# A change to a kernel

A Trainium2 kernel in raw Bass. Each change is traced through the code before it is run; then its result is given, and at the end why.

## The inputs

From the reference program:

~~~python
kernel_name = 'mk_macaron_d1_jaxref_r4_bab598'
_drawn_inputs = setup_inputs
def setup_inputs(seed: int=0):
    np.random.seed(seed)
    _w = jnp.asarray
    def _L0_attn_setup():
        import jax, jax.numpy as jnp
        import numpy as np
        import math
        HIDDEN = 512
        NUM_HEADS = 16
        HEAD_SIZE = HIDDEN // NUM_HEADS
        BATCH = 2
        SEQ = 512
        key = jax.random.key(seed)
        k_x, k_wq, k_bq, k_wo, k_bo = jax.random.split(key, 5)
        scale_in = 1.0 / math.sqrt(HIDDEN)
        return {'x': jax.random.normal(k_x, (BATCH, SEQ, HIDDEN), dtype=jnp.float32), 'Wqkv': jax.random.normal(k_wq, (HIDDEN, 3 * HIDDEN), dtype=jnp.float32) * scale_in, 'bqkv': jax.random.normal(k_bq, (3 * HIDDEN,), dtype=jnp.float32) * 0.01, 'Wo': jax.random.normal(k_wo, (HIDDEN, HIDDEN), dtype=jnp.float32) * scale_in, 'bo': jax.random.normal(k_bo, (HIDDEN,), dtype=jnp.float32) * 0.01}
    _L0_attn_in = _L0_attn_setup()
    def _L0_ffn_setup():
        import jax, jax.numpy as jnp
        import numpy as np
        B, S, D_IN, D_OUT = (4, 512, 512, 512)
        EPS = 1e-10
        key = jax.random.key(seed)
        kx, kw, kb = jax.random.split(key, 3)
        x = jax.random.normal(kx, (B, S, D_IN), dtype=jnp.float32)
        weight = jax.random.normal(kw, (D_OUT, D_IN), dtype=jnp.float32) * 0.02
        bias = jax.random.normal(kb, (D_OUT,), dtype=jnp.float32) * 0.02
        return {'x': x, 'weight': weight, 'bias': bias}
    _L0_ffn_in = _L0_ffn_setup()
    _d = {'L0_attn_x': _L0_attn_in['x'], 'L0_attn_Wqkv': _L0_attn_in['Wqkv'], 'L0_attn_bqkv': _L0_attn_in['bqkv'], 'L0_attn_Wo': _L0_attn_in['Wo'], 'L0_attn_bo': _L0_attn_in['bo'], 'L0_ffn_weight': _L0_ffn_in['weight'], 'L0_ffn_bias': _L0_ffn_in['bias']}
    _x0 = _d['L0_attn_x']
    _d['L0_attn_x'] = jax.random.normal(jax.random.fold_in(jax.random.key(seed), 1), (4, 1024, 512), dtype=_x0.dtype)
    del _x0
    return _d
def setup_inputs(seed=0):
    import zlib
    import numpy as np
    out = dict(_drawn_inputs(seed))
    spreads = {}
    factors = {'L0_attn_bqkv': 5.845, 'L0_attn_bo': 5.996}
    for name, (base, spread) in spreads.items():
        noise = np.random.default_rng([zlib.crc32(name.encode()), seed]).standard_normal(out[name].shape)
        drawn = base * np.exp(spread * noise) if base else spread * noise
        out[name] = jnp.asarray(drawn.astype(out[name].dtype))
    for name, factor in factors.items():
        out[name] = (out[name] * factor).astype(out[name].dtype)
    return out
~~~

## The kernel

This version passes the check below. Parts that the changes do not touch are left out, as marked.

~~~python
# ... lines 1 to 3 stand in the diff
F32 = mybir.dt.float32
F32R = mybir.dt.float32r
BF16 = mybir.dt.bfloat16
ALU = mybir.AluOpType
ACT = mybir.ActivationFunctionType
AX = mybir.AxisListType.X
P = 128
B, S, D = 4, 1024, 512
HEADS, HD = 16, 32
TILES = S // P
KC = D // P
GROUPS = HEADS // 4
CW = 512
CHUNKS = S // CW
QPC = CW // P
SCALE = float(HD) ** -0.5
# ... lines 20 to 22 left out
BIG = 3e38
HI, LO = 0, 1
K_, Q_ = 0, 1
W_COLUMN = {K_: D, Q_: 0}
KEYS = [[(0,), (1,), (2, 3)], [(0,), (1,), (2,), (3,), (4,), (5,), (6, 7)]]
QUERIES = [[(0, (0, 1)), (0, (2,)), (0, (3,))],
           [(0, (0,)), (0, (1,)), (0, (2,)), (0, (3,)), (1, (0, 1)), (1, (2,)), (1, (3,))]]
CHUNK_STEPS = [len(k) for k in KEYS]
STEPS = sum(CHUNK_STEPS)
NSTEP = STEPS * GROUPS
# ... lines 33 to 35 left out
VG = GROUPS - 1
HALF = CW // 2
def step_of(i):
    return (0, KEYS[0][i]) if i < CHUNK_STEPS[0] else (1, KEYS[1][i - CHUNK_STEPS[0]])
def first_query(c, kb):
    return max(0, P * kb - CW * c)
def diagonal(i):
    c, keys = step_of(i)
    return keys[0] >= QPC * c
def live(i):
    c, keys = step_of(i)
    return first_query(c, keys[0]) if len(keys) == 1 else P
DIAGONALS = [i for i in range(STEPS) if diagonal(i)]
def maxima(b, g, c):
    return [("A", b, g, c, kc, tiles) for kc, tiles in QUERIES[c]]
def pieces(b, g):
# ... lines 52 to 99 stand in the diff
    "P | A",
# ... lines 101 to 167 stand in the diff
    "T3.5 O.7",
    "T3.6 F2.4",
    "T3.7 F2.5",
# ... lines 171 to 202 left out
class Slot:
    def __init__(self, b, step, row, rows):
        self.b, self.step, self.row = b, step, row
# ... lines 206 to 218 stand in the diff
        out = []
        for word in text.split():
            if word in nxt:
# ... lines 222 to 226 left out
            of = ended if kind in ("O", "T3", "F2", "X3") else values if kind == "V" else b + 1
            if kind in ("LV", "LO"):
                of = b
# ... lines 230 to 238 left out
    for b in range(B):
# ... lines 240 to 243 left out
        for n, text in enumerate(texts):
            ended = b if b == B - 1 and n >= STEPS * VG else b - 1
            values = b if b == 0 and n < STEPS else b + 1
            slots.append(Slot(b, n, None, rows(text, b, ended, values)))
    slots += [Slot(B, None, q, rows(text, B, B - 1, B)) for q, text in enumerate(TAIL_ROWS)]
    return slots
# ... lines 250 to 260 stand in the diff
OUTPUTS = [u for u in USES if u[0] == "O"]
# ... lines 262 to 267 stand in the diff
    assert small == sorted(small, reverse=True)
SETUP_USES = 6
# ... lines 270 to 275 stand in the diff
class Banks:
    def __init__(self):
        self.of, self.held, self.full, self.freed = {}, {}, {}, {}
        holder, at, full, freed = [None] * RING, 0, 0, 0
# ... lines 280 to 287 left out
        def use(u):
            nonlocal full, freed
            take(u, 4 if u[0] == "A" else 1)
# ... lines 291 to 297 stand in the diff
            use(("setup", k))
        for s in SLOTS:
            if s.step is not None:
# ... lines 301 to 304 left out
def macaron_kernel(nc, x, wqkv, bqkv, wo, bo, wf, bf, out):
    with ExitStack() as ctx:
        def sb(name, shape, dt=F32):
            return ctx.enter_context(nc.sbuf_tensor(name, shape, dt))
        def sem(name):
            return ctx.enter_context(nc.semaphore(name))
# ... lines 311 to 316 left out
        hn = sb("hn", [P, 2, D])
        v = sb("v", [P, TILES, D])
        vx = sb("vx", [P, TILES, P])
# ... lines 320 to 334 stand in the diff
        small = sb("small", [P, 8])
        asum = sb("asum", [P, KC])
        st6 = sb("st6", [P, 3, 2, 6])
        mv = sb("mv", [P, 3, TILES, 2])
        ve = sb("ve", [P, 3, TILES])
# ... lines 340 to 350 stand in the diff
        accv = bank[7]
        ring_full, ring_free, v_done = sem("ring_full"), sem("ring_free"), sem("v_done")
# ... lines 353 to 362 stand in the diff
        w_raw = [sem(f"w_raw{n}") for n in range(RAW)]
        w_kept = [sem(f"w_kept{n}") for n in range(len(WEIGHTS))]
        wqk_in, wv_in, wo_in = [sem(f"wqk_in{j}") for j in range(2)], sem("wv_in"), sem("wo_in")
        st_done = [sem(f"st_done{n}") for n in range(3)]
        mv_done = [sem(f"mv_done{n}") for n in range(3)]
        ve_done = [sem(f"ve_done{n}") for n in range(3)]
        rs_done = [sem(f"rs_done{n}") for n in range(3)]
        hn_done = sem("hn_done")
        xb_done = [sem(f"xb_done{n}") for n in range(3)]
        mcol_done = sem("mcol_done")
        x_in = [sem(f"x_in{t}") for t in range(NX)]
        x_out = [sem(f"x_out{t}") for t in range(NX)]
        mrow_in = [sem(f"mrow_in{c}") for c in range(CHUNKS)]
# ... lines 376 to 379 left out
        def full(u):
            return BANKS.full[u]
        def freed(u, i=0):
            return BANKS.freed[u] + i + 1
        def psum(u, i=0):
            return bank[BANKS.of[u][i]][:, :]
        def split(u):
            return SPLIT[u] + 1
        def block_at(u, h=3, j=None):
            return COUNTED[u] + h * len(u[5]) + (len(u[5]) if j is None else j + 1)
        def block_tiles(u):
            _, b, g, c, kc, tiles = u
            return [(j, r, HALF * j, CW if kc < c else P * (r + 1), 0 if kc < c else CW - P * r)
                    for j, r in enumerate(tiles)]
        def tile(b, t):
            return b * TILES + t + 1
        def group(b, g):
# ... lines 397 to 402 stand in the diff
            return bqk[:, KC * (j == K_) + g:KC * (j == K_) + g + 1]
        def xw(kind, b, t):
            return ("X1" if kind in ("T1", "F1", "T2", "X1") else "X3", b, t)
# ... lines 406 to 415 left out
        def ended(u):
            return (group(u[1], u[2]) - 1) * CHUNKS + u[3]
        def before(b, g):
            return (b, g - 1) if g else (b - 1, GROUPS - 1)
        def query_piece(b, g, c):
            return qT[:, (group(b, g) * CHUNKS + c) % 3, :, :]
        def chunk(b, n):
            return o[:, (b * NCH + n) % NO, :]
        def output_runs(u):
            _, b, t = u
# ... lines 426 to 464 left out
        def _(sp):
# ... lines 466 to 471 left out
                sp.dma_start(x_tile(w), (x if kind == "X1" else xscr)[b, P * t:P * t + P, :])\
# ... lines 473 to 495 left out
            def keep(n):
                sp.wait_ge(w_split, n + 1)
                sp.dma_start(wscr[n], home(WEIGHTS[n]).bitcast(F32)).then_inc(w_kept[n], 16)
            def load_qk(u):
                _, b, g, j, _ = u
# ... lines 501 to 503 left out
                sp.wait_ge(w_kept[n], 16)
                sp.wait_ge(ring_full, full(u))
                sp.dma_start(wqk[:, j, :, :, :].rearrange("p l k n -> p l (k n)").bitcast(F32), wscr[n])\
# ... lines 507 to 524 stand in the diff
                    load_x(w)
                elif kind == "LO":
                    sp.wait_ge(ring_full, full(("V", b, TILES - 1)))
                    for g in range(KC):
                        sp.wait_ge(w_kept[WAT["WO", g]], 16)
                        sp.dma_start(wvo[:, :, g, :].bitcast(F32), wscr[WAT["WO", g]]).then_inc(wo_in, 16)
                elif kind == "LV":
                    sp.wait_ge(ring_full, full(("O", b - 1, TILES - 1)))
                    for k in range(KC):
                        sp.wait_ge(w_kept[WAT["WV", k]], 16)
                        sp.dma_start(wvo[:, :, k, :].bitcast(F32), wscr[WAT["WV", k]]).then_inc(wv_in, 16)
# ... lines 536 to 544 left out
            for k, s in enumerate(SLOTS):
# ... lines 546 to 554 left out
                        load_raw(n + RAW)
                for w in s.loads:
                    load(w)
# ... lines 558 to 565 stand in the diff
                if u[0] == "F2":
                    store(u)
            for n in range(NX):
                sp.wait_ge(x_out[n], 16 * len(XLOADS[n::NX]))
        @block.gpsimd
        def _(pool):
            nc.gpsimd.memset(ident[:, :], 0.0).then_inc(set_pool, 1)
            nc.gpsimd.memset(mask[:, :], 0.0).then_inc(set_pool, 1)
            nc.gpsimd.memset(ones[:, :], 1.0).then_inc(set_pool, 1)
            nc.gpsimd.memset(small[:, 4:5], -0.5).then_inc(set_pool, 1)
            pool.wait_ge(set_pool, 4)
            nc.gpsimd.affine_select(out=ident[:, :], in_=ident[:, :], compare_op=ALU.not_equal, fill=1.0, base=0,
                                    pattern=[[-1, P]], channel_multiplier=1).then_inc(set_pool, 1)
            nc.gpsimd.affine_select(out=mask[:, CW:CW + P], in_=mask[:, CW:CW + P], compare_op=ALU.is_ge, fill=NEG,
                                    base=0, pattern=[[-1, P]], channel_multiplier=1).then_inc(set_pool, 1)
# ... lines 581 to 593 stand in the diff
                nc.gpsimd.tensor_tensor(to[:, LO, :], raw(n), to[:, HI, :].bitcast(F32), ALU.subtract).then_inc(w_split, 1)
            def rsqrt(b, l, t):
                pool.wait_ge(mv_done[l], tile(b, t))
# ... lines 597 to 601 left out
            def add_bias(u):
                kind, b, t = u
                l = int(kind[1]) - 1
                to = x_tile(xw(kind, b, t))
                pool.wait_ge(hn_done, TURN[u] + 1)
# ... lines 607 to 612 stand in the diff
                pool.wait_ge(o_hi, OUTPUTS.index(u) + 1)
                for g, n, of in output_runs(u):
                    i = nc.gpsimd.tensor_tensor(to[:, LO, g:g + n, :], of, to[:, HI, g:g + n, :].bitcast(F32), ALU.subtract)
# ... lines 616 to 628 left out
            nc.gpsimd.tensor_scalar(hb[:, :], hb[:, :], 0.5, 0.0, ALU.mult, ALU.add).then_inc(set_hb, 1)
            pool.wait_ge(set_hb, 1)
            for k, s in enumerate(SLOTS):
                after = SLOTS[k + 1] if k + 1 < len(SLOTS) else None
                if k and SLOTS[k - 1].step is not None:
                    residual_rsqrt(SLOTS[k - 1])
# ... lines 635 to 647 stand in the diff
                for u in NORMALISED[k]:
                    add_bias(u)
                if s.step is None:
# ... lines 651 to 654 left out
        def _(dve):
# ... lines 656 to 659 left out
            def thresholds():
                of = psum(SUM)[:, 0:1]
# ... lines 662 to 703 left out
            def low(u, dst, src, hi, first=None):
                dve.wait_ge(hi_done, split(u))
                if first is None:
                    i = nc.vector.tensor_tensor(dst, src, hi.bitcast(F32), ALU.subtract)
                else:
                    i = nc.vector.scalar_tensor_tensor(dst, src, first[0], hi.bitcast(F32), first[1], ALU.subtract)
                i.then_inc(ring_free, 1)
            def residual(u, l):
                kind, b, t = u
                dve.wait_ge(ring_full, full(u))
                to = x_tile(xw(kind, b, t))
                if l == 1:
                    dve.wait_ge(*loaded(xw(kind, b, t)))
                    nc.vector.tensor_tensor(to, psum(u), to, ALU.add).then_inc(ring_free, 1)
                else:
                    dve.wait_ge(xb_done[l], tile(b, t))
                    nc.vector.scalar_tensor_tensor(to, psum(u), small[:, 5:6], to, ALU.mult, ALU.add).then_inc(ring_free, 1)
            def maximum(u):
# ... lines 722 to 762 stand in the diff
                    maximum(u)
                elif kind == "P":
# ... lines 765 to 775 stand in the diff
                    at = slice(P * u[2], P * u[2] + P)
                    low(u, hT[:, LO, :, at], blocks(u), hT[:, HI, :, at])
                elif kind in ("T1", "T3"):
                    to = split_tile(taker(u))
# ... lines 780 to 785 left out
            for k, s in enumerate(SLOTS):
                if k == 0:
                    for u in NORMALISED[0]:
                        normal(u)
                    feedforward_weights()
# ... lines 791 to 801 stand in the diff
                for u in s.uses():
                    if u not in PRODUCTS:
# ... lines 804 to 817 left out
        def _(act):
# ... lines 819 to 822 left out
            for n in range(KC):
                nc.scalar.activation(o[:, 0, P * n:P * n + P], ones[:, :], ACT.Identity, scale=0.0,
                                     bias=bqk[:, 2 * KC + n:2 * KC + n + 1]).then_inc(set_act, 1)
            for n in BY_ACT:
                act.wait_ge(ring_full, full(TURNED[n]))
                nc.scalar.activation(wfT[:, n, :], psum(TURNED[n]), ACT.Identity).then_inc(set_wfT, 1)
            def high(u):
                kind, b = u[0], u[1]
                act.wait_ge(ring_full, full(u))
                if kind == "P":
                    _, b, g, j, c = u
# ... lines 834 to 845 stand in the diff
                    at = HAT[taker(u)]
                    if at >= 2:
                        act.wait_ge(ring_full, full(HEAVY[at - 2]))
                    i = nc.scalar.activation(split_tile(taker(u))[:, HI, :, :], blocks(u), ACT.Identity)
                i.then_inc(hi_done, 1)
            def keep_values(u):
                _, b, t = u
                act.wait_ge(ring_full, full(u))
                if b and t == 0:
                    act.wait_ge(value_done, step(b - 1, STEPS * VG))
                parts = v_parts(b)
# ... lines 857 to 865 stand in the diff
                elif at == NO - RAW - 2 * (KEPT - 1):
                    for w in range(DIRECT, len(WEIGHTS)):
# ... lines 868 to 885 stand in the diff
                    act.wait_ge(w_kept[n - KEPT], 16)
                nc.scalar.activation(home(WEIGHTS[n])[:, HI, :], raw(n), ACT.Identity).then_inc(w_hi, 1)
            def high_output(u):
                _, b, t = u
                at = HAT[u]
                if at >= 2:
                    act.wait_ge(ring_full, full(HEAVY[at - 2]))
                act.wait_ge(ring_free, freed(("C", b, GROUPS - 1, t // QPC)))
                for g, n, of in output_runs(u):
                    i = nc.scalar.activation(split_tile(u)[:, HI, g:g + n, :], of, ACT.Identity)
                i.then_inc(o_hi, 1)
# ... lines 897 to 927 stand in the diff
                    elif u[0] == "V":
                        keep_values(u)
# ... lines 930 to 932 left out
        def _(pe):
            def bank_free(u, i=0):
                if BANKS.held[u][i] is None:
                    return
                w, n = BANKS.held[u][i]
                if w in [TURNED[n] for n in BY_ACT]:
                    pe.wait_ge(set_wfT, BY_ACT.index(TURNED.index(w)) + 1)
                elif w[0] == "S":
                    pe.wait_ge(s_exp, 4 * step(w[1], w[2]) + n + 1)
                elif w[0] == "V":
# ... lines 943 to 948 stand in the diff
            for n in range(KC):
                pe.wait_ge(set_sum, n + 1)
                m = nc.tensor.matmul(psum(SUM)[:, 0:1], ones[:, :], asum[:, n:n + 1], start=(n == 0), stop=(n == KC - 1))
            m.then_inc(ring_full, 1)
# ... lines 953 to 970 left out
            def use(u):
# ... lines 972 to 1005 left out
                elif kind == "P":
                    _, b, g, j, c = u
                    if g == 0:
                        pe.wait_ge(ring_free, freed(("T2", b, QPC * c + QPC - 1)))
                    if b or g:
                        pe.wait_ge(wqk_in[j], 16 * (group(b, g) - 1))
# ... lines 1012 to 1014 left out
                elif kind == "A":
                    _, b, g, c, kc, _ = u
# ... lines 1017 to 1032 stand in the diff
                    if c == 0:
                        pe.wait_ge(a_max, block_at(maxima(b, g, 0)[-1]))
                    else:
# ... lines 1036 to 1049 stand in the diff
                u = ("S", b, n)
                parts = [(kb, min(first_query(c, kb), HALF), HALF - HALF * j if len(keys) > 1 else first_query(c, kb))
                         for j, kb in enumerate(keys)]
                for term, (x, y) in enumerate(((HI, HI), (LO, HI), (HI, LO))):
                    for kb, off, at in parts:
                        for h in range(4):
                            if term == 0 and kb == keys[0]:
                                bank_free(u, h)
                            row = slice(HD * h, HD * h + HD)
                            nc.tensor.matmul(psum(u, h)[:, at:at + CW - off], kT[g % 2][row, x, P * kb:P * kb + P],
# ... lines 1060 to 1069 stand in the diff
            def values(b, n):
                g, i = n // STEPS, n % STEPS
                c, keys = step_of(i)
                at = step(b, n)
                if keys[0] == 0 and at:
                    pe.wait_ge(accv_free, b * NCH + CHUNKS * g + c)
# ... lines 1076 to 1082 stand in the diff
                    off = first_query(c, kb)
# ... lines 1084 to 1090 stand in the diff
                b, n = s.b, s.step
                if b == B and s.row == 0:
                    values(B - 1, NSTEP - 1)
# ... lines 1094 to 1102 left out
def kernel(**inputs):
# ... lines 1104 to 1109 left out
    for name in _INS:
        a = _np.ascontiguousarray(inputs[name])
        arrays[f"in_{name}_dram"] = a
        args.append(nc.dram_tensor(f"in_{name}_dram", a.shape, _mybir.dt.from_np(a.dtype), kind="ExternalInput").ap())
    for i, (shape, dtype) in enumerate(_OUTS):
        dt = _mybir.dt.from_np(_np.dtype(dtype))
        args.append(nc.dram_tensor(f"out_{i}_dram", shape, dt, kind="ExternalOutput").ap())
# ... lines 1117 to 1120 left out
~~~

## The check

Each version is built for the chip and then run in the instruction-level simulator with its race detector on. The run must end, and the outputs must be finite and agree with the reference within bounds. A version can fail by a data race, a semaphore race, a deadlock, NaN or inf, wrong values, a read of memory that it has not written, or a refusal by the build. The simulator fills memory that was never written with NaN and refuses most reads of bytes that still belong to an earlier tile. The race detector takes semaphore waits and drains, with what follows from them, as order. Queue order serves between TensorE's matmuls and transposes, except in the row-tile case below; on another engine it does not order a compute instruction's write after an earlier compute instruction's read, whatever the distance. It also counts as data races, when nothing orders them, two engines on one PSUM bank and 32-partition quadrant, reads included; two matmuls from different row tiles of one tiling mode into one bank and quadrant; and two Pool instructions in which different Q7 cores both read or both write the same 16 partitions, the cores being counted from each operand's start partition. A wait on an engine's compute instruction covers its earlier compute instructions. Most reads of SBUF or PSUM bytes last written under another tensor's name are refused, padding included.

## Change 1, to the kernel above

~~~diff
--- before.py
+++ after.py
@@ -1,3 +1,4 @@
+import itertools
 from contextlib import ExitStack
 import concourse.bass as bass
 from concourse import mybir
@@ -52,48 +53,48 @@
     second = (Q_, K_) if g == 0 else (K_, Q_)
     return [("P", b, g, K_, 0), ("P", b, g, Q_, 0)] + [("P", b, g, j, 1) for j in second]
 GROUP0_ROWS = (
-    "C P | A | LO",
-    "N M P | A | X3.0",
+    "P | A | LO",
+    "C M P | A | X3.0",
     "P | A | X3.1",
-    "C O.0 | A | X3.2",
-    "O.1 | A | X3.3",
-    "N T3.0 O.2 | A",
+    "O.0 | A | X3.2",
+    "C O.1 | A | X3.3",
+    "T3.0 O.2 | A",
     "M F2.0 | A | X3.4",
     "T3.1 O.3 | A",
     "T3.2 F2.1 | A | X3.5",
     "F2.2 P | A",
 )
 GROUP1_ROWS = (
-    "C T3.3 P | A | X3.6",
-    "N M F2.3 P | A | X3.7",
+    "T3.3 P | A | X3.6",
+    "C M F2.3 P | A | X3.7",
     "P | A",
-    "C O.4 | A",
-    "O.5 | A",
-    "N T3.4 O.6 | A",
+    "O.4 | A",
+    "C O.5 | A",
+    "T3.4 O.6 | A",
     "M F2.4 | A",
     "T3.5 O.7 | A | X1.0",
     "T3.6 F2.5 | A | LV X1.1",
     "T3.7 F2.6 P | A | X1.2",
 )
 GROUP2_ROWS = (
-    "C T1.0 F2.7 P | A | X1.3",
-    "N M T1.1 F1.0 P | A | X1.4",
+    "T1.0 F2.7 P | A | X1.3",
+    "C M T1.1 F1.0 P | A | X1.4",
     "T1.2 F1.1 P | A | X1.5",
-    "C T1.3 F1.2 | A | X1.6",
-    "T2.0 T1.4 F1.3 | A",
-    "N T2.1 T1.5 F1.4 | A | X1.7",
+    "T1.3 F1.2 | A | X1.6",
+    "C T2.0 T1.4 F1.3 | A",
+    "T2.1 T1.5 F1.4 | A | X1.7",
     "M T1.6 F1.5 | A",
     "T2.2 T1.7 F1.6 | A",
     "T2.3 F1.7 | A",
     "T2.4 P | A",
 )
 GROUP3_ROWS = (
-    "C T2.5 P | A",
-    "N M T2.6 V.0 | A",
+    "T2.5 P | A",
+    "C M T2.6 V.0 | A",
     "T2.7 V.1 | A",
+    "P | A",
     "C P | A",
-    "P | A",
-    "N V.2 | A",
+    "V.2 | A",
     "M V.3 V.4 | A",
     "V.5 | A",
     "V.6 V.7 | A",
@@ -101,67 +102,67 @@
 )
 FIRST_ROWS = (
     "V.4 | A | X1.0",
-    "N M V.5 | A | X1.1 | W",
+    "M V.5 | A | X1.1 | W",
     "P | A | X1.2",
-    "C V.6 | A | X1.3 | W",
-    "V.7 | A | X1.4",
-    "N T1.0 | A | X1.5 | W",
+    "V.6 | A | X1.3 | W",
+    "C V.7 | A | X1.4",
+    "T1.0 | A | X1.5 | W",
     "M F1.0 | A | X1.6",
     "T1.1 | A | | W",
     "F1.1 | A",
     "T1.2 P | A",
 )
 FIRST_GROUP1_ROWS = (
-    "C F1.2 P | A",
-    "N M P | A",
+    "F1.2 P | A",
+    "C M P | A",
     "T1.3 P | A",
-    "C F1.3 | A",
-    "T1.4 | A",
-    "N F1.4 | A",
+    "F1.3 | A",
+    "C T1.4 | A",
+    "F1.4 | A",
     "M | A",
     "T1.5 | A",
     "F1.5 | A",
     "P | A",
 )
 FIRST_GROUP2_ROWS = (
-    "C P | A",
-    "N M T2.0 P | A",
+    "P | A",
+    "C M T2.0 P | A",
     "T2.1 T1.6 P | A | X1.7",
-    "C F1.6 | A",
-    "T2.2 | A",
-    "N T2.3 T1.7 | A",
+    "F1.6 | A",
+    "C T2.2 | A",
+    "T2.3 T1.7 | A",
     "M F1.7 | A",
     "T2.4 T2.5 | A",
     "T2.6 T2.7 | A",
     "P | A",
 )
 FIRST_GROUP3_ROWS = (
+    "P | A",
+    "C M V.0 | A",
+    "V.1 | A",
+    "P | A",
     "C P | A",
-    "N M V.0 | A",
-    "V.1 | A",
-    "C P | A",
-    "P | A",
-    "N V.2 | A",
+    "V.2 | A",
     "M V.3 V.4 | A",
     "V.5 | A",
     "V.6 V.7 | A",
     "P | A",
 )
 LAST_ROWS = (
-    "C | A",
-    "N M | | X3.0",
+    " | A",
+    "C M | | X3.0",
     " | | X3.1",
     "C | | X3.2",
     "O.0 | | X3.3",
-    "N O.1",
+    "O.1",
     "T3.0 O.2 | | X3.4",
     "T3.1 F2.0 O.3 | | X3.5",
     "T3.2 F2.1",
     "T3.3 F2.2",
 )
 TAIL_ROWS = (
-    "C F2.3 | | X3.6",
-    " | | X3.7",
+    "F2.3 | | X3.6",
+    "C | | X3.7",
     "O.4",
     "O.5",
     "T3.4 O.6",
@@ -206,13 +207,14 @@
         self.whole, self.blocks, self.loads, weights = rows
         self.weights = [n for _, n in weights]
     def uses(self):
-        return self.blocks + self.whole
+        sums = [u for u in self.whole if u[0] == "C"]
+        return sums + self.blocks + [u for u in self.whole if u[0] != "C"]
 def plan():
     nxt = {
         "P": iter([u for b in range(B) for g in range(GROUPS) for u in pieces(b, g)]),
         "A": iter([u for b in range(B) for g in range(GROUPS) for c in range(CHUNKS) for u in maxima(b, g, c)]),
         **{kind: iter([(kind, b, g, c) for b in range(B) for g in range(GROUPS) for c in range(CHUNKS)])
-           for kind in ("M", "N", "C")},
+           for kind in ("M", "C")},
         "W": iter([("W", n) for n in range(len(WEIGHTS))]),
     }
     def words(text, b, ended, values):
@@ -250,11 +252,10 @@
 SLOTS = plan()
 USES = [u for s in SLOTS for u in s.uses()]
 assert len(USES) == len(set(USES))
-SPLIT = {u: n for n, u in enumerate([u for s in SLOTS for kinds in ("M N", "T1 T2 T3", "P") for u in s.uses()
+SPLIT = {u: n for n, u in enumerate([u for s in SLOTS for kinds in ("T1 T2 T3", "P") for u in s.uses()
                                      if u[0] in kinds.split()])}
 BLOCKS = [u for u in USES if u[0] == "A"]
 COUNTED = {u: 4 * sum(len(w[5]) for w in BLOCKS[:n]) for n, u in enumerate(BLOCKS)}
-EARLIER = {u: BLOCKS[n - 1] if n else None for n, u in enumerate(BLOCKS)}
 TRANSPOSED = [u for u in USES if u[0] in ("T1", "T2", "T3")]
 TURN = {u: n for n, u in enumerate(TRANSPOSED)}
 VALUES = {u: n for n, u in enumerate([u for u in USES if u[0] == "V"])}
@@ -262,6 +263,7 @@
 HEAVY = [u for u in USES if u[0] in ("F1", "F2", "O")]
 HAT = {u: n for n, u in enumerate(HEAVY)}
 NORMALISED = [[u for u in s.uses() if u in TURN] for s in SLOTS[1:]] + [[]]
+ROWS = {u: n for n, u in enumerate([u for u in USES if u[0] == "M"])}
 PRODUCTS = {u for u in USES if u[0] in ("P", "F1", "O", "F2", "V")}
 for s in SLOTS:
     small = [u not in PRODUCTS for u in s.uses()]
@@ -270,6 +272,25 @@
 SUM, TURNED, BIAS = ("setup", 0), [("setup", 1 + n) for n in range(KC)], ("setup", 1 + KC)
 BY_ACT = (0, 2)
 RING = 7
+NPROB = 3
+def homes():
+    free, at, total = [0] * NPROB, [], None
+    for n in range(B * NSTEP):
+        first = step_of(n % STEPS)[1][0] == 0
+        here = min(range(NPROB), key=lambda m: free[m])
+        assert free[here] <= n
+        if first and total is not None:
+            free[total] = n + 2
+        if first:
+            total = here
+        free[here] = B * NSTEP + NPROB if first else n + 2
+        at.append(here)
+    return at
+HOME = homes()
+def chunk_first(n):
+    i = n % STEPS
+    return n - i + (0 if i < CHUNK_STEPS[0] else CHUNK_STEPS[0])
+ADDED = list(itertools.accumulate(len(step_of(n % STEPS)[1]) - (chunk_first(n) == n) for n in range(B * NSTEP)))
 XLOADS = [("X1", 0, t) for t in range(NX)] + [w for s in SLOTS for w in s.loads if w[0] in ("X1", "X3")]
 XAT = {w: n for n, w in enumerate(XLOADS)}
 assert len(XAT) == 2 * B * TILES
@@ -291,7 +312,7 @@
             if u != BIAS:
                 full += 1
                 self.full[u] = full
-            if u[0] not in ("A", "V") and u not in [TURNED[n] for n in BY_ACT]:
+            if u[0] not in ("A", "V", "M") and u not in [TURNED[n] for n in BY_ACT]:
                 self.freed[u] = freed
                 freed += len(self.of[u])
         for k in range(SETUP_USES):
@@ -320,15 +341,14 @@
         kT = [sb(f"kT{n}", [P, 2, S], F32R) for n in range(2)]
         qT = sb("qT", [P, 3, 2, CW], F32R)
         mneg = sb("mneg", [P, CHUNKS, CW], F32R)
-        prob = sb("prob", [P, 2, 4, CW])
+        prob = sb("prob", [P, NPROB, 4, CW])
         o = sb("o", [P, NO, CW])
-        masked_scores = sb("masked_scores", [P, 4, CW])
-        rall = sb("rall", [8, CW], F32R)
+        masked_scores = sb("masked_scores", [P, 2, CW])
+        inverse = sb("inverse", [P, CW])
         mask = sb("mask", [P, CW + P], BF16)
         ident = sb("ident", [P, P])
         ones = sb("ones", [P, P])
         onesr = sb("onesr", [P, P], F32R)
-        pick = sb("pick", [8, P], F32R)
         hb = sb("hb", [P, D])
         bo2 = sb("bo2", [P, D])
         bqk = sb("bqk", [P, 3 * KC])
@@ -340,11 +360,7 @@
         rstd = sb("rstd", [P, 3, TILES])
         mst = sb("mst", [P, 3, 4 * QPC])
         mcol = sb("mcol", [P, 4 * QPC])
-        ssum = sb("ssum", [P, 3, 4 * QPC])
-        msh = sb("msh", [P, 2, 4 * QPC])
-        rcol = sb("rcol", [P, 4 * QPC])
-        mrow = sb("mrow", [4 * QPC, 2, 2, P], F32R)
-        rrow = sb("rrow", [4 * QPC, 2, P], F32R)
+        mrow = sb("mrow", [4 * QPC, CHUNKS, P], F32R)
         wscr = nc.dram_tensor("weight_scratch", [len(WEIGHTS), P, 2, CW], F32, kind="Internal").ap()
         xscr = nc.dram_tensor("residual_scratch", [B, S, D], F32, kind="Internal").ap()
         bank = [ctx.enter_context(nc.psum_tensor(f"bank{n}", [P, CW], F32)) for n in range(8)]
@@ -353,10 +369,9 @@
         hi_done = sem("hi_done")
         s_full, s_exp = sem("s_full"), sem("s_exp")
         masked = sem("masked")
-        a_max, a_free, shift_done, shift_exp, inverse_done = (sem("a_max"), sem("a_free"), sem("shift_done"),
-                                                              sem("shift_exp"), sem("inverse_done"))
+        a_max, row_done, inverse_done = sem("a_max"), sem("row_done"), sem("inverse_done")
+        added, added_pool = sem("added"), sem("added_pool")
         accv_free = sem("accv_free")
-        rall_in, pick_set = sem("rall_in"), sem("pick_set")
         value_done = sem("value_done")
         o_hi, o_split = sem("o_hi"), sem("o_split")
         w_hi, w_split = sem("w_hi"), sem("w_split")
@@ -397,6 +412,17 @@
             return b * GROUPS + g + 1
         def step(b, n):
             return b * NSTEP + n
+        def additions(n, heads):
+            c, keys = step_of(n % STEPS)
+            for j, kb in enumerate(keys):
+                off = first_query(c, kb)
+                yield (prob[:, HOME[chunk_first(n)], heads, off:CW],
+                       prob[:, HOME[n], heads, off - HALF * j:CW - HALF * j])
+        def diagonals(n):
+            return len(DIAGONALS) * (n // STEPS) + DIAGONALS.index(n % STEPS) + 1
+        def last_step(u):
+            _, b, g, c = u
+            return step(b, STEPS * g + (STEPS if c else CHUNK_STEPS[0]) - 1)
         def blocks(u):
             return psum(u).rearrange("p (k n) -> p k n", k=KC)
         def bias_of(j, g):
@@ -507,18 +533,8 @@
                     .then_inc(wqk_in[j], 16)
             def rows(u):
                 _, b, g, c = u
-                sp.wait_ge(ring_free, freed(u))
-                for part in (HI, LO):
-                    sp.dma_start(mneg[part:P:HD, c, :].bitcast(F32), mrow[:, c, part, :].bitcast(F32))\
-                        .then_inc(mrow_in[c], 16)
-            def inverse_rows(u):
-                _, b, g, c = u
-                sp.wait_ge(ring_free, freed(u))
-                if ended(u):
-                    sp.wait_ge(ring_full, full(("C", b, g, c - 1) if c else ("C", *before(b, g), 1)))
-                for part in (HI, LO):
-                    sp.dma_start(rall[4 * part:4 * part + 4, :].bitcast(F32), rrow[:, part, :].bitcast(F32))\
-                        .then_inc(rall_in, 16)
+                sp.wait_ge(row_done, ROWS[u] + 1)
+                sp.dma_start(mneg[0:P:HD, c, :].bitcast(F32), mrow[:, c, :].bitcast(F32)).then_inc(mrow_in[c], 16)
             def load(w):
                 kind, b = w[0], w[1]
                 if kind in ("X1", "X3"):
@@ -558,8 +574,6 @@
                 for u in s.uses():
                     if u[0] == "M":
                         rows(u)
-                    elif u[0] == "N":
-                        inverse_rows(u)
                     elif u[0] == "P" and u[4] == CHUNKS - 1:
                         load_qk(u)
             for u in SLOTS[-1].uses():
@@ -581,13 +595,6 @@
             pool.wait_ge(set_pool, 6)
             nc.gpsimd.memset(onesr[:, :].bitcast(F32), 1.0).then_inc(set_pool, 1)
             pool.wait_ge(set_pool, 7)
-            nc.gpsimd.memset(pick[:, :].bitcast(F32), 0.0).then_inc(pick_set, 1)
-            for part in (HI, LO):
-                pool.wait_ge(pick_set, part + 1)
-                to = pick[:, :].rearrange("p (h n) -> p h n", h=4)
-                nc.gpsimd.affine_select(out=to, in_=to.bitcast(F32), compare_op=ALU.not_equal, fill=1.0, base=-4 * part,
-                                        pattern=[[-1, 4], [0, HD]], channel_multiplier=1).then_inc(pick_set, 1)
-            pool.wait_ge(pick_set, 3)
             def weights(n):
                 to = home(WEIGHTS[n])
                 pool.wait_ge(w_hi, n + 1)
@@ -607,6 +614,19 @@
                 if (l, b, t) == (1, 0, 0):
                     pool.wait_ge(ring_free, freed(BIAS))
                 nc.gpsimd.tensor_tensor(to, to, (bo2 if l == 1 else hb)[:, :], ALU.add).then_inc(xb_done[l], 1)
+            def add(n):
+                f = chunk_first(n)
+                if n == f:
+                    return
+                if diagonal(n % STEPS):
+                    pool.wait_ge(masked, diagonals(n))
+                else:
+                    pool.wait_ge(s_exp, 4 * n + 4)
+                pool.wait_ge(value_done, f + 1)
+                for j, (to, of) in enumerate(additions(n, slice(3, 4))):
+                    if ADDED[n - 1]:
+                        pool.wait_ge(added_pool, ADDED[n - 1] + j)
+                    nc.gpsimd.tensor_tensor(to, to, of, ALU.add).then_inc(added_pool, 1)
             def split_output(u):
                 _, b, t = u
                 to = split_tile(u)
@@ -635,13 +655,17 @@
                 first_rsqrt(k + 2 if s.step is None else k + 1)
                 if s.step is not None:
                     i = s.step % STEPS
+                    n = step(s.b, s.step)
+                    if n:
+                        add(n - 1)
                     if diagonal(i):
-                        n = step(s.b, s.step)
                         at, m = live(i), len(step_of(i)[1])
-                        part = prob[:, n % 2, :, at:at + m * P].rearrange("p h (m q) -> p h m q", m=m)
+                        part = prob[:, HOME[n], :, at:at + m * P].rearrange("p h (m q) -> p h m q", m=m)
                         pool.wait_ge(s_exp, 4 * n + 4)
                         nc.gpsimd.affine_select(out=part, in_=part, compare_op=ALU.is_ge, fill=0.0, base=0,
                                                 pattern=[[0, 4], [0, m], [1, P]], channel_multiplier=-1).then_inc(masked, 1)
+                if (s.b, s.row) == (B, 0):
+                    add(B * NSTEP - 1)
                 for u in after.uses() if after is not None else []:
                     if u[0] == "O":
                         split_output(u)
@@ -722,41 +746,41 @@
                 _, b, g, c, kc, _ = u
                 dve.wait_ge(ring_full, full(u))
                 for h in range(4):
-                    if EARLIER[u] is not None:
-                        dve.wait_ge(a_free, block_at(EARLIER[u], h))
+                    written = COUNTED[u] + max(0, h - 1) * len(u[5])
+                    if kc == c and written:
+                        dve.wait_ge(a_max, written)
                     for j, r, at, n, off in block_tiles(u):
-                        to = 4 * h + r
-                        nc.vector.tensor_tensor_reduce(masked_scores[:, h, at:at + n], psum(u, h)[:, at:at + n],
-                                                       mask[:, off:off + n], -SCALE, BIG, ALU.add, ALU.min,
-                                                       mst[:, c + kc, to:to + 1]).then_inc(a_max, 1)
+                        of, to = psum(u, h)[:, at:at + n], mst[:, c + kc, 4 * h + r:4 * h + r + 1]
+                        if kc < c:
+                            i = nc.vector.tensor_reduce(to, of, AX, ALU.max)
+                        else:
+                            i = nc.vector.tensor_tensor_reduce(masked_scores[:, h % 2, at:at + n], of, mask[:, off:off + n], 1.0, -BIG,
+                                                               ALU.add, ALU.max, to)
+                        i.then_inc(a_max, 1)
                 if u == maxima(b, g, 1)[-1]:
                     dve.wait_ge(a_max, block_at(u))
-                    nc.vector.tensor_tensor(mcol[:, :], mst[:, 1, :], mst[:, 2, :], ALU.min).then_inc(mcol_done, 1)
-                    dve.wait_ge(mcol_done, group(b, g))
-                    for n in range(2):
-                        i = nc.vector.tensor_tensor(msh[:, n, :], mst[:, 1 + n, :], mcol[:, :], ALU.subtract)
-                    i.then_inc(shift_done, 1)
-            def combine(u):
-                at = group(u[1], u[2])
-                dve.wait_ge(shift_exp, at)
-                nc.vector.tensor_tensor(msh[:, :, :], msh[:, :, :], ssum[:, 1:3, :], ALU.mult).then_inc(inverse_done, 1)
-                dve.wait_ge(inverse_done, 4 * at - 2)
-                nc.vector.tensor_tensor(msh[:, 0, :], msh[:, 0, :], msh[:, 1, :], ALU.add).then_inc(inverse_done, 1)
-            def inverse(u):
-                _, b, g, c = u
-                if c == 0:
-                    dve.wait_ge(a_free, block_at(maxima(b, g, 0)[-1]))
+                    nc.vector.tensor_tensor(mcol[:, :], mst[:, 1, :], mst[:, 2, :], ALU.max).then_inc(mcol_done, 1)
+            def add(n):
+                f = chunk_first(n)
+                if n == f:
+                    return
+                if diagonal(n % STEPS):
+                    dve.wait_ge(masked, diagonals(n))
                 else:
-                    dve.wait_ge(inverse_done, 4 * group(b, g) - 1)
-                if ended(u):
-                    dve.wait_ge(ring_full, full(("N", b, g, c - 1) if c else ("N", *before(b, g), 1)))
-                nc.vector.reciprocal(rcol[:, :], msh[:, 0, :] if c else ssum[:, 0, :]).then_inc(inverse_done, 1)
+                    dve.wait_ge(s_exp, 4 * n + 3)
+                dve.wait_ge(value_done, f + 1)
+                for j, (to, of) in enumerate(additions(n, slice(0, 3))):
+                    if ADDED[n - 1]:
+                        dve.wait_ge(added, ADDED[n - 1] + j)
+                    nc.vector.tensor_tensor(to, to, of, ALU.add).then_inc(added, 1)
             def scaled(u):
                 _, b, g, c = u
+                dve.wait_ge(ring_full, full(u))
+                nc.vector.reciprocal(inverse[:, :], psum(u)).then_inc(inverse_done, 1)
+                dve.wait_ge(inverse_done, ended(u) + 1)
                 dve.wait_ge(accv_free, ended(u) + 1)
-                dve.wait_ge(ring_full, full(u))
                 of = chunk(b, CHUNKS * g + c)
-                nc.vector.tensor_tensor(of, psum(u), of, ALU.mult).then_inc(ring_free, 1)
+                nc.vector.tensor_tensor(of, of, inverse[:, :], ALU.mult).then_inc(ring_free, 1)
             def use(u):
                 kind, b = u[0], u[1]
                 if kind == "A":
@@ -765,11 +789,6 @@
                     _, b, g, j, c = u
                     to = query_piece(b, g, c) if j == Q_ else kT[g % 2][:, :, CW * c:CW * c + CW]
                     low(u, to[:, LO, :], psum(u), to[:, HI, :], (bias_of(j, g), ALU.add))
-                elif kind == "M":
-                    c = u[3]
-                    low(u, mrow[:, c, LO, :], psum(u)[0:4 * QPC, 0:P], mrow[:, c, HI, :], (1.0 / SCALE, ALU.mult))
-                elif kind == "N":
-                    low(u, rrow[:, LO, :], psum(u)[0:4 * QPC, 0:P], rrow[:, HI, :])
                 elif kind == "C":
                     scaled(u)
                 elif kind == "T2":
@@ -791,11 +810,10 @@
                     output_bias()
                 if s.step is None:
                     first_stats(k)
-                for u in s.uses():
-                    if u[0] == "N":
-                        inverse(u)
-                    elif u[0] == "C" and u[3] == 0:
-                        combine(u)
+                if s.step is not None and step(s.b, s.step):
+                    add(step(s.b, s.step) - 1)
+                elif (s.b, s.row) == (B, 0):
+                    add(B * NSTEP - 1)
                 if s.step is None and k > 1:
                     for u in NORMALISED[k]:
                         normal(u)
@@ -834,12 +852,6 @@
                     to = query_piece(b, g, c) if j == Q_ else kT[g % 2][:, :, CW * c:CW * c + CW]
                     i = nc.scalar.activation(to[:, HI, :], psum(u), ACT.Identity,
                                              bias=bias_of(j, g))
-                elif kind == "M":
-                    i = nc.scalar.activation(mrow[:, u[3], HI, :], psum(u)[0:4 * QPC, 0:P], ACT.Identity, scale=1.0 / SCALE)
-                elif kind == "N":
-                    if ended(u):
-                        act.wait_ge(rall_in, 32 * ended(u))
-                    i = nc.scalar.activation(rrow[:, HI, :], psum(u)[0:4 * QPC, 0:P], ACT.Identity)
                 elif kind == "T2":
                     i = nc.scalar.activation(hT[:, HI, :, P * u[2]:P * u[2] + P], blocks(u), ACT.Identity)
                 else:
@@ -857,9 +869,11 @@
                 for at, to in parts:
                     i = nc.scalar.activation(to[:, t, :], psum(u)[:, at], ACT.Identity)
                 i.then_inc(v_done, 1)
-            def evacuate(u):
-                _, b, g, c = u
-                at = ended(u)
+            def row(u):
+                act.wait_ge(ring_full, full(u))
+                nc.scalar.activation(mrow[:, u[3], :], psum(u)[0:4 * QPC, 0:P], ACT.Identity, scale=-1.0).then_inc(row_done, 1)
+            def evacuate(b, g, c):
+                at = ended(("C", b, g, c))
                 if at >= NO:
                     pb, pn = (at - NO) // NCH, (at - NO) % NCH
                     act.wait_ge(o_split, pb * TILES + QPC * (pn % CHUNKS + 1))
@@ -868,18 +882,6 @@
                         act.wait_ge(w_kept[w], 16)
                 act.wait_ge(value_done, step(b, g * STEPS + (STEPS if c else CHUNK_STEPS[0])))
                 nc.scalar.activation(chunk(b, CHUNKS * g + c), accv[:, :], ACT.Identity).then_inc(accv_free, 1)
-            def block_sums(u, heads):
-                _, b, g, c, kc, _ = u
-                for h in heads:
-                    for j, r, at, n, _ in block_tiles(u):
-                        to = 4 * h + r
-                        act.wait_ge(a_max, block_at(u, h, j))
-                        of = masked_scores[:, h, at:at + n]
-                        nc.scalar.activation(of, of, ACT.Exp, bias=mst[:, c + kc, to:to + 1], scale=-1.0,
-                                             accum_out=ssum[:, c + kc, to:to + 1]).then_inc(a_free, 1)
-                if u == maxima(b, g, 1)[-1] and 3 in heads:
-                    act.wait_ge(shift_done, group(b, g))
-                    nc.scalar.activation(msh[:, :, :], msh[:, :, :], ACT.Exp, scale=-1.0).then_inc(shift_exp, 1)
             def high_weights(n):
                 act.wait_ge(w_raw[n % RAW], 16 * (n // RAW + 1))
                 if n >= DIRECT + KEPT:
@@ -897,31 +899,39 @@
             def exponentials(b, n):
                 off = live(n % STEPS)
                 at = step(b, n)
+                held = [m for m in range(at) if HOME[m] == HOME[at]][-1:]
+                for m in held:
+                    if chunk_first(m) == m:
+                        i = m % STEPS
+                        act.wait_ge(ring_full, full(("C", m // NSTEP, m % NSTEP // STEPS, 1 if i else 0)))
+                    else:
+                        act.wait_ge(value_done, m + 1)
+                        act.wait_ge(added, ADDED[m])
+                        act.wait_ge(added_pool, ADDED[m])
                 for h in range(4):
-                    nc.scalar.activation(prob[:, at % 2, h, off:CW], psum(("S", b, n), h)[:, off:CW], ACT.Exp, scale=SCALE)\
+                    nc.scalar.activation(prob[:, HOME[at], h, off:CW], psum(("S", b, n), h)[:, off:CW], ACT.Exp, scale=SCALE)\
                         .then_inc(s_exp, 1)
             for k, s in enumerate(SLOTS):
                 b = s.b
                 if s.step is not None:
                     act.wait_ge(s_full, step(b, s.step) + 1)
-                    if step(b, s.step) >= 2:
-                        act.wait_ge(value_done, step(b, s.step) - 1)
                     exponentials(b, s.step)
-                if k and SLOTS[k - 1].blocks:
-                    block_sums(SLOTS[k - 1].blocks[-1], (3,))
+                    g, i = s.step // STEPS, s.step % STEPS
+                    if i == CHUNK_STEPS[0]:
+                        evacuate(b, g, 0)
+                    elif i == 0 and step(b, s.step):
+                        evacuate(*before(b, g), 1)
+                elif (b, s.row) == (B, 0):
+                    evacuate(B - 1, GROUPS - 1, 1)
                 for u in s.uses():
-                    if u[0] in ("M", "N"):
-                        high(u)
-                    elif u[0] == "C":
-                        evacuate(u)
+                    if u[0] == "M":
+                        row(u)
                 for u in s.uses():
                     if u[0] in ("T1", "T2", "T3"):
                         high(u)
                 for u in (SLOTS[k + 1].uses() if k + 1 < len(SLOTS) else []):
                     if u[0] == "O":
                         high_output(u)
-                for u in s.blocks:
-                    block_sums(u, range(4) if u != s.blocks[-1] else range(3))
                 for u in s.uses():
                     if u[0] == "P":
                         high(u)
@@ -943,6 +953,8 @@
                     pe.wait_ge(v_done, VALUES[w] + 1)
                 elif w[0] == "A":
                     pe.wait_ge(a_max, block_at(w, n))
+                elif w[0] == "M":
+                    pe.wait_ge(row_done, ROWS[w] + 1)
                 else:
                     pe.wait_ge(ring_free, freed(w, n))
             pe.wait_ge(set_pool, 6)
@@ -1017,16 +1029,15 @@
                     pe.wait_ge(ring_free, freed(("P", b, g, Q_, c)))
                     if kc:
                         pe.wait_ge(ring_free, freed(("P", b, g, K_, kc)))
-                    for term, (x, y) in enumerate(((HI, HI), (LO, HI), (HI, LO))):
-                        for j, r, at, keys, _ in block_tiles(u):
-                            n = max(HALF, keys)
-                            for h in range(4):
-                                if term == 0 and j == 0:
-                                    bank_free(u, h)
-                                row = slice(HD * h, HD * h + HD)
-                                m = nc.tensor.matmul(psum(u, h)[:, at:at + n], query_piece(b, g, c)[row, x, P * r:P * r + P],
-                                                     kT[g % 2][row, y, CW * kc:CW * kc + n], start=(term == 0 and j == 0),
-                                                     stop=(term == 2 and j == len(u[5]) - 1))
+                    for j, r, at, keys, _ in block_tiles(u):
+                        n = max(HALF, keys)
+                        for h in range(4):
+                            if j == 0:
+                                bank_free(u, h)
+                            row = slice(HD * h, HD * h + HD)
+                            m = nc.tensor.matmul(psum(u, h)[:, at:at + n], query_piece(b, g, c)[row, HI, P * r:P * r + P],
+                                                 kT[g % 2][row, HI, CW * kc:CW * kc + n], start=(j == 0),
+                                                 stop=(j == len(u[5]) - 1))
                     m.then_inc(ring_full, 1)
                 elif kind == "M":
                     _, b, g, c = u
@@ -1036,14 +1047,14 @@
                         pe.wait_ge(mcol_done, group(b, g))
                     nc.tensor.transpose(psum(u)[0:4 * QPC, 0:P], mst[:, 0, :] if c == 0 else mcol[:, :], ident[:, :])\
                         .then_inc(ring_full, 1)
-                elif kind == "N":
-                    _, b, g, c = u
-                    pe.wait_ge(inverse_done, 4 * (group(b, g) - 1) + (4 if c else 1))
-                    nc.tensor.transpose(psum(u)[0:4 * QPC, 0:P], rcol[:, :], ident[:, :]).then_inc(ring_full, 1)
                 elif kind == "C":
-                    pe.wait_ge(pick_set, 3)
-                    pe.wait_ge(rall_in, 32 * (ended(u) + 1))
-                    nc.tensor.matmul(psum(u), pick[:, :], rall[:, :], start=True, stop=True).then_inc(ring_full, 1)
+                    n = last_step(u)
+                    pe.wait_ge(added, ADDED[n])
+                    pe.wait_ge(added_pool, ADDED[n])
+                    for h in range(4):
+                        m = nc.tensor.matmul(psum(u)[HD * h:HD * h + HD, :], ones[:, 0:HD], prob[:, HOME[chunk_first(n)], h, :],
+                                             start=True, stop=True)
+                    m.then_inc(ring_full, 1)
             def scores(b, n):
                 g, i = n // STEPS, n % STEPS
                 c, keys = step_of(i)
@@ -1060,10 +1071,10 @@
                                              query_piece(b, g, c)[row, y, off:CW], start=(term == 0 and kb == keys[0]),
                                              stop=False)
                 if keys[0] == 0:
-                    pe.wait_ge(mrow_in[c], 32 * group(b, g))
+                    pe.wait_ge(mrow_in[c], 16 * group(b, g))
                 for kb, off, at in parts:
                     for h in range(4):
-                        row = slice(HD * h, HD * h + 2)
+                        row = slice(HD * h, HD * h + 1)
                         m = nc.tensor.matmul(psum(u, h)[:, at:at + CW - off], onesr[row, :], mneg[row, c, off:CW],
                                              start=False, stop=(kb == keys[-1]))
                 m.then_inc(s_full, 1)
@@ -1076,7 +1087,7 @@
                 if g == 0:
                     pe.wait_ge(v_done, VALUES["V", b, keys[-1]] + 1)
                 if diagonal(i):
-                    pe.wait_ge(masked, len(DIAGONALS) * (b * GROUPS + g) + DIAGONALS.index(i) + 1)
+                    pe.wait_ge(masked, diagonals(at))
                 else:
                     pe.wait_ge(s_exp, 4 * at + 4)
                 for j, kb in enumerate(keys):
@@ -1084,7 +1095,7 @@
                     of = off - HALF * j
                     for h in range(4):
                         m = nc.tensor.matmul(accv[HD * h:HD * h + HD, off:CW], v_of(b, g, kb, h),
-                                             prob[:, at % 2, h, of:of + CW - off], start=(kb == 0),
+                                             prob[:, HOME[at], h, of:of + CW - off], start=(kb == 0),
                                              stop=(kb == QPC * (c + 1) - 1))
                 m.then_inc(value_done, 1)
             for s in SLOTS:
~~~

### Trace

1. Hunks in order.
- `itertools` is imported.
- Row tables: N is gone. C moves to rows 1 and 4 (LAST rows 1 and 3, TAIL row 1).
- `uses()` puts C first. `plan`, `SPLIT` and `EARLIER` change, and `ROWS` is new.
- `homes()`, `HOME`, `chunk_first` and `ADDED` are new. M leaves `ring_free`.
- SBUF: `prob` has 3 slots, `masked_scores` 2, `inverse` is new, `mrow` is single. `rall`, `pick`, `ssum`, `msh`, `rcol` and `rrow` are gone.
- Semaphores: `row_done`, `added` and `added_pool` are new.
- SP: one DMA per M. Pool: `add` for head 3. DVE: `maximum`, `add` for heads 0-2, `scaled`.
- ACT: `row`, `evacuate` by step, new waits in `exponentials`.
- PE: A has one term, C becomes ones x prob, the shift row has K=1.

2. Word counts. C in batch 0 is 1+2+2+2 = 7. Batches 1 to 3 have 8 each, giving 31, and the tail has 1, so 32 = 4*4*2. P in FIRST_GROUP3 and GROUP3 stays at rows 0, 3, 4 and 9. The order C, A, M, T, then products satisfies `small == sorted(small, reverse=True)`.

3. `homes()` by hand. n=0 takes home 0 (total); 1→1 (free 3); 2→2 (free 4); 3 is first and takes 1, home 0 is freed at 5; 4→2; 5→0; 6→2; 7→0; 8→2; 9→0 (free 11); 10 is first and takes 2, home 1 is freed at 12; 11→0; 12→1; 13 is first and takes 0, home 2 is freed at 15; 14→1; 15→2. The assert holds and the pattern repeats. A holder m is always at most at-2.

4. Is a prob slot overwritten too early? For an ordinary holder ACT waits `value_done` m+1, `added` ADDED[m] and `added_pool` ADDED[m]. These cover `values` and the two adds. A total waits `ring_full` of its C, and C itself waited for both add counters. Step 5 finds C(0,0,0) in slot 4 before exp(5), and C of chunk 1 in slot 11 before exp(12). Closed by `act.wait_ge(ring_full, full(("C", ...` and its else branch.

5. Are the additions right? ADDED starts 0, 1, 3, and n=3 adds 0. For n=2 with keys (2,3), key 2 adds prob 256:512 to total 256:512. Key 3 adds prob 128:256 to total 384:512. `scores` puts key 3's query 256+x at column x, and exp starts at `live` = 128, so every column read is written. Affine_select covers 128:384, which holds both diagonal blocks. The two adds overlap at 384:512, and `ADDED[n - 1] + j` orders them. Engines split by head. The total still feeds `values(f)`, but `value_done, f + 1` is waited first. Every first step is a single key 0 with offset 0, so the total has all 512 columns.

6. `maximum`. The first A has COUNTED 0 and no wait. For head 2 the count is COUNTED+len, so head 0 is finished; for head 3, head 1 is. That covers the alternating `h % 2`. Pair tiles write 0:128 and 256:512, disjoint. The kc<c blocks write only `mst`. Does removing `a_free` expose `mst[:, 0]` to the M transpose? M c=0 is issued by PE in row 6 and the next group's first A in a later row. `dve.wait_ge(ring_full, full(u))` therefore covers the transpose. `mst[:, 1:3]` is read by the mcol operation; PE waits `mcol_done` before M c=1, and DVE waits for a later A before rewriting. The same chain guards `mcol`.

7. Sign and scale. The maximum is of raw scores, masked by adding NEG with a start of -BIG. `scale=-1.0` gives -max, and exp applies SCALE. The earlier version produced the same quantity through -SCALE and 1/SCALE. Dropping the low parts moves only the shift. The denominator now sums the same exponentials as the numerator, so the shift cancels. The masked values are zeroed before either use.

8. M path. `mrow_in[c]` gets 16 per group and `scores` waits 16*group. Is `mrow` rewritten while its DMA reads? PE waited for that DMA in `scores` of the chunk, before the shift row, M of the next group follows on PE, and ACT waits its `ring_full`. The `mneg` rewrite follows `row_done`, which comes after those score matmuls. Banks held by M wait `row_done`, and M is out of both `freed` and ring_free increments. DVE's `use` gets M with no printed branch; lines 780 to 785 are left out, so that cannot be settled.

9. C path. Four matmuls write quadrants 0, 32, 64 and 96 of one bank with start=True. Zero regions are per bank and quadrant, so none clears another. These are column tiles over all 128 rows, not row tiles. `ones` is covered by `set_pool` 6. Reciprocal reads PSUM as its single PSUM input and the multiply reads two SBUF operands starting at partition 0. Is `inverse` rewritten while the previous multiply reads it? Later DVE adds increment `added` after that multiply, PE waits them before the next C, and DVE waits that C. The wait `ended(u) + 1` matches one increment per C.

10. Deadlock. In slot n DVE and Pool run `add(n-1)` before slot n's uses, needing exp(n-1), its mask and values(f) from slot f+1 ≤ n-1. exp(n) needs adds up to n-2, from slot n-1's start. In LAST, C in row 3 needs add(32) at the start of slot 33, and `scaled` needs the evacuation in ACT's slot 33, which precedes `high_output`. That evacuation needs values(32). In the tail, row 0 has values, add and evacuate, and row 1 has C before O.4. C stands before A in `uses()`, so a bank that A must wait for cannot hold C back. The PE slot body is in lines 1094 to 1102, left out, so the interleaving of scores and values is only inferred from the tail.

11. Removed waits. `pick_set` also ordered Pool's onesr memset, but the first scores precede the first C, so another wait already served them. `accv` still has `value_done` before evacuation and `accv_free` before a new chunk. `hi_done` now counts T then P per slot, the order in which ACT issues them.

12. Space. Added: prob 8192 + inverse 2048 = 10240. Removed: masked_scores 4096, rall 2048, pick 512, mrow 1024, rrow 1024, small columns 384, total 9088. Growth is 1152 bytes per partition. NO, NX and other sizes are left out, so the total cannot be formed. The argument order `tensor_reduce(to, of, AX, ALU.max)` cannot be checked from printed lines either.

13. Weighing. No certain fault is found. The riskiest new access is the exponential overwriting a prob slot whose total is still being summed, closed by the `ring_full` wait on its C. What remains is the unseen DVE branch, the space and the PE slot order. The forecast is a pass.

Verdict before the run: it passes the check (chance of passing: 80 in 100).

### Result

The version passed the check. It also gave the right result on a Trainium2 chip.

## Why change 1 passed

A near version failed with a data race:

~~~text
RaceCondition: Single-core race (core 0)
WRITE(masked_scores) without proper synchronization with prior op WRITE(masked_scores) which is DVE instruction #92, but this WRITE is only synchronized with DVE instructions through #89.
[cut]
~~~

From that version to this one:

~~~diff
--- before.py
+++ after.py
@@ -153,10 +153,10 @@
     "C M | | X3.0",
     " | | X3.1",
-    " | | X3.2",
-    "C | | X3.3",
-    "O.0",
-    "T3.0 O.1 | | X3.4",
-    "T3.1 F2.0 O.2 | | X3.5",
-    "T3.2 F2.1 O.3",
+    "C | | X3.2",
+    "O.0 | | X3.3",
+    "O.1",
+    "T3.0 O.2 | | X3.4",
+    "T3.1 F2.0 O.3 | | X3.5",
+    "T3.2 F2.1",
     "T3.3 F2.2",
 )
@@ -344,5 +344,5 @@
         prob = sb("prob", [P, NPROB, 4, CW])
         o = sb("o", [P, NO, CW])
-        masked_scores = sb("masked_scores", [P, CW])
+        masked_scores = sb("masked_scores", [P, 2, CW])
         inverse = sb("inverse", [P, CW])
         mask = sb("mask", [P, CW + P], BF16)
@@ -747,4 +747,7 @@
                 dve.wait_ge(ring_full, full(u))
                 for h in range(4):
+                    written = COUNTED[u] + max(0, h - 1) * len(u[5])
+                    if kc == c and written:
+                        dve.wait_ge(a_max, written)
                     for j, r, at, n, off in block_tiles(u):
                         of, to = psum(u, h)[:, at:at + n], mst[:, c + kc, 4 * h + r:4 * h + r + 1]
@@ -752,5 +755,5 @@
                             i = nc.vector.tensor_reduce(to, of, AX, ALU.max)
                         else:
-                            i = nc.vector.tensor_tensor_reduce(masked_scores[:, at:at + n], of, mask[:, off:off + n], 1.0, -BIG,
+                            i = nc.vector.tensor_tensor_reduce(masked_scores[:, h % 2, at:at + n], of, mask[:, off:off + n], 1.0, -BIG,
                                                                ALU.add, ALU.max, to)
                         i.then_inc(a_max, 1)
~~~

The riskiest place is the `masked_scores` scratch output of `tensor_tensor_reduce`. Before, each head had its own slot, and a rewrite in a later block waited on `a_free`, which ACT raised after waiting `a_max`. The change removes `block_sums` and that wait, and cuts the buffer to two slots, so heads of one block now reuse bytes.

Nothing reads the scratch any more, but two writes to the same bytes still need order. The stated check takes semaphore waits and drains as order, not a non-TensorE queue. The line that supplies it is `dve.wait_ge(a_max, written)`, with `written = COUNTED[u] + max(0, h - 1) * len(u[5])`. For heads 0 and 1 this covers every earlier block. For heads 2 and 3 it also covers heads 0 and 1 respectively, the last users of slot `h % 2`. In the first block, `len(u[5])` is 2, so the waits are none, none, 2 and 4. Its two tiles write 0:128 and 256:512 and do not overlap.

The near version had one `[P, CW]` buffer and no such wait. Its message reports a WRITE of `masked_scores` against DVE instruction #92, synchronized only through #89. The pair is likely two heads of one diagonal block; the message does not name the second instruction. That version's row tables also differed, but the message concerns only this buffer.

The trace in hindsight. Step 6 decided it, though it proved only heads 2 and 3; heads 0 and 1 are covered by `COUNTED[u]`, which it left unsaid.

False words:
- Step 6, "The first A has COUNTED 0 and no wait": only heads 0 and 1 have none. Heads 2 and 3 wait for 2 and 4.
- Step 4, "Step 5 finds C(0,0,0) in slot 4": step 5 does not treat slots. The row tables give slots 4 and 11, as claimed.

The build and run settle the doubts on space, the `tensor_reduce` arguments, the unprinted M handling in DVE's `use`, and the PE slot order. Steps 8, 10, 11 and 12 leaned there on left-out lines or inference.

To carry over. When a change removes a scratch buffer's reader and its semaphore, or gives the buffer fewer slots, check that each overlapping rewrite on VectorE still waits for the earlier write, even if nobody reads the bytes.
